# A change to a kernel

A Trainium2 kernel in raw Bass. Each change is traced through the code before it is run; then its result is given, and at the end why.

## The kernel

This version passes the check below. Parts that the changes do not touch are left out, as marked.

~~~python
import concourse.bass as bass
from concourse import mybir
from contextlib import ExitStack
F32 = mybir.dt.float32
F32R = mybir.dt.float32r
ACT = mybir.ActivationFunctionType
ALU = mybir.AluOpType
AX = mybir.AxisListType
P = 128
BANK = 512
HILO = 2
QK_BITES = 4
# ... lines 13 to 20 left out
def wait(eng, sem, value):
    if isinstance(value, int) and value <= 0:
        return
    eng.wait_ge(sem, value)
# ... lines 25 to 28 left out
def build_constants(nc, ctx):
    ident = ctx.enter_context(nc.sbuf_tensor("ident", [P, P], F32))
    ident_zeroed = ctx.enter_context(nc.semaphore("ident_zeroed"))
    ident_ready = ctx.enter_context(nc.semaphore("ident_ready"))
    passed = ctx.enter_context(nc.semaphore("passed"))
    return ident, ident_zeroed, ident_ready, passed
def build_attention(nc, x, xT_parts, Wq, Wk, Wv, o_dram, const, xT, qk_hi, qk_lo, early):
    B, _, _, KC, N = xT_parts.shape
    H, D, E = Wq.shape
    TILES = N // P
    HP = TILES
    CH = BANK // P
    PAIR_T = 2 * TILES
    IT_T = 2 * PAIR_T
    ITS = B * H // 4
# ... lines 44 to 48 left out
    T_PAIRS = TILES // 2
    GROUPS = B * T_PAIRS
    ASM = 12
    assert 2 * E == P and HP == 8 and SCALE == 0.125
    ident, ident_zeroed, ident_ready, _ = const
    FIRST_WORK = [("x^T", g) for g in range(T_PAIRS)] + [("bite", k) for k in range(QK_BITES)]
    rest = iter(range(T_PAIRS, GROUPS))
    FIRST_WORK += [("x^T", next(rest)) for _ in range(T_PAIRS)]
    for k in range(V_BITES):
        FIRST_WORK.append(("bite", QK_BITES + k))
        FIRST_WORK += [("x^T", next(rest)) for _ in range((GROUPS - 2 * T_PAIRS) // V_BITES)]
    with ExitStack() as ctx:
        def sb(name, shape, dt=F32):
            return ctx.enter_context(nc.sbuf_tensor(name, shape, dt))
        def sem(name):
            return ctx.enter_context(nc.semaphore(name))
        w_raw = sb("w_raw", [P, 2, KC, 2 * E])
        w_hi = sb("w_hi", [P, 2, KC, 2 * E], F32R)
        w_lo = sb("w_lo", [P, 2, KC, 2 * E], F32R)
        wv_raw = sb("wv_raw", [P, KC, 4 * E])
        wv_hi = sb("wv_hi", [P, KC, 4 * E], F32R)
        wv_lo = sb("wv_lo", [P, KC, 4 * E], F32R)
# ... lines 71 to 79 left out
        o_out = sb("o_out", [P, 2, TILES, 2 * E])
# ... lines 81 to 83 left out
        scores = [ctx.enter_context(nc.psum_tensor(f"scores{i}", [P, N], F32)) for i in range(2)]
        pT_ps = [ctx.enter_context(nc.psum_tensor(f"pT_ps{i}", [P, CH, P], F32)) for i in range(2)]
        av_ps = ctx.enter_context(nc.psum_tensor("av_ps", [P, BANK], F32))
        misc_ps = ctx.enter_context(nc.psum_tensor("misc_ps", [P, BANK], F32))
        x_tok = [buf.rearrange("p (t d) -> p t d", d=D)
                 for buf in (probs[:, :, :].rearrange("p a n -> p (a n)"),
                             o_out[:, :, :, :].rearrange("p a t e -> p (a t e)"))]
        def xT_place(b):
# ... lines 92 to 95 left out
            both = (pT_lo[:, b - 1].rearrange("p m n -> p (m n)")
                    .rearrange("p (a k n) -> p a k n", a=HILO, k=KC))
            return both[:, 0], both[:, 1]
        FIRST_BANKS = (misc_ps, av_ps)
        xT_ps = [bank[:, 0:BANK].rearrange("p (k n) -> p k n", k=KC) for bank in scores]
        x_in = [sem(f"x_in{b}") for b in range(B)]
# ... lines 102 to 104 left out
        xT_stored = [sem(f"xT_stored{b}") for b in range(B)]
# ... lines 106 to 145 left out
        def bites_before(it, pair, u):
            return bites_to(pair, it) + (V_BITES if pair == 0 else 0) + sum(x < u for x in BITE_SLOTS[pair])
        def v_view(bank):
            return bank[:, :].rearrange("p (m a h e) -> p a m h e", m=2, a=2, h=2)
# ... lines 150 to 153 left out
        def _(sp):
            def load_w(g, head):
                wait_then(sp, w_split, g, const[3])
                for i, w in enumerate((Wq, Wk)):
                    for k in range(KC):
# ... lines 159 to 161 left out
            def load_wv(it, head):
                wait_then(sp, wv_split, it, const[3])
                for k in range(KC):
# ... lines 165 to 222 left out
            def load_x(b):
                wait(sp, x_transposed, T_PAIRS * (b - 1))
                sp.dma_start(x_tok[b % 2], x[b].rearrange("(t p) d -> p t d", p=P)).then_inc(x_in[b], 16)
            load_x(0)
            load_w(0, 0)
            load_wv(0, 0)
            load_x(1)
            load_w(1, 2)
            load_x(2)
# ... lines 232 to 235 left out
            load_x(3)
            for b in (1, 2, 3, 0):
                store_xT(b)
            for b in range(B):
# ... lines 240 to 250 left out
            early.load_o(sp, 0)
            early.load_o(sp, 1)
            store_o(PAIRS - 1, 1, B - 1, H - 2)
            sp.wait_ge(o_stored, 16 * PAIRS)
        @block.gpsimd
        def _(pool):
# ... lines 257 to 274 left out
            pool.memset(ident[:, :], 0.0).then_inc(ident_zeroed, 1)
            pool.wait_ge(ident_zeroed, 1)
            pool.affine_select(out=ident[:, :], in_=ident[:, :], compare_op=ALU.not_equal, fill=1.0,
# ... lines 278 to 286 left out
        def _(pe):
# ... lines 288 to 290 left out
            def bite(g, k, of_it, bank):
                if k < QK_BITES:
# ... lines 293 to 295 left out
                    for n, (w, part) in enumerate(((w_hi, 0), (w_lo, 0), (w_hi, 1))):
                        for kc in range(KC):
                            last = pe.matmul(bank[:, :], w[:, i, kc, :], xT[:, part, kc, cols],
                                             start=(n == 0 and kc == 0), stop=(n == 2 and kc == KC - 1))
                else:
                    wait(pe, wv_split, of_it + 1)
                    for m in range(2):
                        mt = 2 * (k - QK_BITES) + m
                        for n, (w, part) in enumerate(((wv_hi, 0), (wv_lo, 0), (wv_hi, 1))):
                            for kc in range(KC):
                                last = pe.matmul(bank[:, m * 4 * E:(m + 1) * 4 * E],
                                                 xT[:, part, kc, mt * P:(mt + 1) * P], w[:, kc, :],
                                                 start=(n == 0 and kc == 0), stop=(n == 2 and kc == KC - 1))
                last.then_inc(bite_ready, 1)
            def score(it, tt):
                T = it * IT_T + tt
                pair, u = divmod(tt, PAIR_T)
                h, j = divmod(u, TILES)
# ... lines 314 to 318 left out
                for c in range(N // BANK):
                    cols = slice(c * BANK, (c + 1) * BANK)
                    pe.matmul(scores[tt % 2][:, cols], q, k_hh[:, par, h, cols], start=True, stop=False)
                    last = pe.matmul(scores[tt % 2][:, cols], q, k_ll[:, par, h, cols], start=False, stop=True)
                last.then_inc(scores_ready, 1)
            def slot(it, tt):
# ... lines 325 to 329 left out
                if exists(it, tt):
                    wait(pe, probs_ready, T + 1)
                    for half in range(2):
                        wait(pe, pT_lo_done, 2 * T + half - 1)
                        for m in range(CH):
                            mt = half * CH + m
                            last = pe.transpose(pT_ps[half][:, m, :], probs[:, tt % 2, mt * P:(mt + 1) * P],
                                                ident[:, :])
                        last.then_inc(pT_ready, 1)
                if (not first or tt >= CH) and exists(it, tt, -CH):
# ... lines 340 to 350 left out
                    for mt in (2 * part, 2 * part + 1):
                        v = v_st[:, 2 * vpar, mt, h].rearrange("p a e -> p (a e)")
                        pe.matmul(av_ps[:, :], v, pT_hi[:, cpar, mt, :], start=(mt == 0), stop=False)
                        last = pe.matmul(av_ps[:, :], v, pT_lo[:, cpar, mt, :], start=False, stop=(mt == HP - 1))
                    if part == CH - 1:
                        last.then_inc(av_ready, 1)
# ... lines 357 to 362 left out
                if tt % CH == 0 and (not first or tt >= 2 * CH) and exists(it, tt, -2 * CH):
# ... lines 364 to 370 left out
                    for m in range(CH):
                        last = pe.transpose(misc_ps[:, m * P:(m + 1) * P],
                                            oT[:, (tt // CH) % 2, m * P:(m + 1) * P], ident[:, :])
                    last.then_inc(fold_ready, 1)
            pe.wait_ge(ident_ready, 1)
            for kind, n in FIRST_WORK:
# ... lines 377 to 380 left out
                else:
# ... lines 382 to 384 left out
                    for t in range(2):
                        for k in range(KC):
                            last = pe.transpose(xT_ps[n % 2][:, k, t * P:(t + 1) * P],
                                                x_tok[b % 2][:, 2 * i + t, k * P:(k + 1) * P], ident[:, :])
                    last.then_inc(x_transposed, 1)
# ... lines 390 to 394 left out
        def _(act):
            def bite_hi(g, k, of_it, before, bank):
                wait(act, bite_ready, before + 1)
                if k < QK_BITES:
                    i, c = divmod(k, 2)
                    wait(act, qk_laid, 16 * ASM * g)
                    act.activation(qk_hi[:, i, c * BANK:(c + 1) * BANK], bank[:, :], ACT.Copy,
                                   scale=SCALE if i == 0 else 1.0).then_inc(bite_hi_done, 1)
                else:
                    wait(act, av_ready, 8 * of_it - 4)
                    wait(act, v_moved, 16 * of_it)
                    act.activation(v_part(k, 0), v_view(bank), ACT.Copy).then_inc(bite_hi_done, 1)
# ... lines 407 to 413 left out
            def slot(it, tt):
# ... lines 415 to 420 left out
                if tt % CH == 0 and (not first or tt >= 2 * CH) and exists(it, tt, -2 * CH):
# ... lines 422 to 424 left out
                    act.activation(oT[:, (tt // CH) % 2, :], av_ps[:, :], ACT.Copy).then_inc(oT_done, 1)
# ... lines 426 to 430 left out
                if exists(it, tt):
# ... lines 432 to 434 left out
                    for half in range(2):
                        wait(act, pT_ready, 2 * T + half + 1)
                        act.activation(pT_hi[:, (tt // CH) % 2, half * CH:(half + 1) * CH,
                                             (tt % CH) * P:(tt % CH + 1) * P],
                                       pT_ps[half][:, :, :], ACT.Copy).then_inc(pT_hi_done, 1)
            for kind, n in FIRST_WORK:
                if kind == "bite":
                    bite_hi(0, n, 0, n, FIRST_BANKS[n % 2])
                else:
                    b, i = divmod(n, T_PAIRS)
                    act.wait_ge(x_transposed, n + 1)
                    act.activation(xT_place(b)[0][:, :, i * 2 * P:(i + 1) * 2 * P], xT_ps[n % 2], ACT.Copy
# ... lines 447 to 450 left out
        def _(dve):
            def bite_lo(k, before, bank):
                wait(dve, bite_hi_done, before + 1)
                if k < QK_BITES:
                    i, c = divmod(k, 2)
                    cols = slice(c * BANK, (c + 1) * BANK)
                    dve.scalar_tensor_tensor(out=qk_lo[:, i, cols], in0=bank[:, :],
                                             scalar=SCALE if i == 0 else 1.0, in1=qk_hi[:, i, cols].bitcast(F32),
                                             op0=ALU.mult, op1=ALU.subtract).then_inc(bite_lo_done, 1)
                else:
                    dve.tensor_tensor(v_part(k, 1), v_view(bank), v_part(k, 0).bitcast(F32), ALU.subtract
# ... lines 462 to 467 left out
            def slot(it, tt):
# ... lines 469 to 474 left out
                if tt % CH == 1 and (not first or tt >= 2 * CH) and exists(it, tt, -2 * CH - 1):
# ... lines 476 to 483 left out
                    dve.tensor_reduce(o_sum[:, :, :], misc_ps[:, :].rearrange("p (m a e) -> p m e a", m=CH, a=2),
                                      AX.X, ALU.add).then_inc(fold_read, 1)
# ... lines 486 to 489 left out
                    dve.tensor_tensor(o_out[:, fpair, half * CH:(half + 1) * CH, h * E:(h + 1) * E],
                                      o_sum[:, :, :], inv_sum[:, :].rearrange("p (m a) -> p m a", a=1)
                                      .broadcast_to([P, CH, E]), ALU.mult).then_inc(o_done, 1)
# ... lines 493 to 515 left out
class ForProjection:
    RING = 3
    TILES = 2
    def __init__(self, nc, ctx, xT, qk_hi, qk_lo, o_dram, Wp):
        HE, D = Wp.shape
        CC = HE // P
# ... lines 522 to 527 left out
        self.o_tok = [qk_lo[:, i].bitcast(F32) for i in range(self.TILES)]
# ... lines 529 to 535 left out
    def load_o(self, sp, s):
        sp.dma_start(self.o_tok[s % self.RING], self.o_rows[s * P:(s + 1) * P, :]).then_inc(self.o_in[s % self.RING], 16)
    def split_wp_high(self, act):
        act.wait_ge(self.wp_in, 32)
        act.activation(self.wp_hi, self.wp_raw, ACT.Copy).then_inc(self.wp_hi_done, 1)
# ... lines 541 to 543 left out
class ExpertWeights:
    def __init__(self, nc, ctx, W1, W2):
        _, D, HID = W1.shape
        self.W1, self.W2 = W1, W2
        shapes = ([P, D // P, HID], [P, HID // P, D])
# ... lines 549 to 554 left out
    def load(self, sp, i, e):
        W = (self.W1, self.W2)[i]
        sp.dma_start(self.raw[i][:, :, :], W[e].rearrange("(k p) n -> p k n", p=P)).then_inc(self.loaded[i], 16)
    def split_high(self, act, i, e):
        act.wait_ge(self.loaded[i], 16 * (e + 1))
        act.activation(self.high[i][:, :, :], self.raw[i][:, :, :], ACT.Copy).then_inc(self.high_done[i], 1)
    def split_low(self, pool, i, e):
        pool.wait_ge(self.high_done[i], e + 1)
        pool.tensor_tensor(self.low[i][:, :, :], self.raw[i][:, :, :], self.high[i][:, :, :].bitcast(F32),
                           ALU.subtract).then_inc(self.split[i], 1)
def build_project_route(nc, o_dram, x, bp, ctx_in, conv_w, conv_b, Wg, x2, xe_dram, early, weights, const):
    B, N, D = x.shape
    HE = o_dram.shape[2]
    CC = HE // P
    S = ctx_in.shape[1]
    RATE = conv_w.shape[0]
    TILES = B * N // P
    TB = N // P
    HALF = N // 2
    TC = (S - RATE) // RATE + 1
    KC = D // P
    EX = Wg.shape[1]
    CAP = N // EX
    HT = HALF // P
    CT, CP = divmod(HALF - TC, P)
    MT, MP = divmod(N - S, P)
    SC = S - P * (TB - 1 - MT)
# ... lines 582 to 590 stand in the diff
    with ExitStack() as ctx:
        def sb(name, shape, dt=F32):
            return ctx.enter_context(nc.sbuf_tensor(name, shape, dt))
        def psum(name, shape):
            return ctx.enter_context(nc.psum_tensor(name, shape, F32))
        def sem(name):
            return ctx.enter_context(nc.semaphore(name))
        wp_hi, wp_lo, wp_split, o_in = early.wp_hi, early.wp_lo, early.wp_split, early.o_in
        bp_all = sb("bp_all", [P, D])
        eps = sb("eps", [P, 1])
        o_tok = early.o_tok + [sb("o_tok", [P, HE])[:, :]]
        oT_hi = sb("oT_hi", [P, LAG + 1, CC, P], F32R)
        oT_lo = sb("oT_lo", [P, LAG + 1, CC, P], F32R)
        x1 = sb("x1", [P, TILES, D])
        stats = sb("stats1", [P, 2, 6])
        moments = sb("moments1", [P, 2, 2])
        root = sb("root1", [P, 2])
        scale = sb("scale1", [P, 2])
# ... lines 609 to 615 stand in the diff
        scale2 = sb("scale2", [P, TB])
        before = sb("before", [P, P])
        ones = sb("ones", [P, P])
        rank = sb("rank", [P, EX])
        lower = sb("lower", [P, EX, EX])
        base = sb("base", [P, B, EX])
        logits = sb("logits", [P, TB, EX])
        top = sb("top", [P, TB])
        gates = sb("gates", [P, TB, EX])
# ... lines 625 to 640 left out
        inside = sb("inside", [P, TB, EX])
        kept = sb("kept", [P, TB, EX])
        row = sb("row", [P, TB])
        send_to = sb("send_to", [P, TILES], mybir.dt.uint32)
        oT_ps = [psum(f"oT_ps{i}", [P, CC, P]) for i in range(2)]
# ... lines 646 to 653 stand in the diff
        consts_set = sem("consts_set")
        x_in = [sem(f"x1_x_in{b}") for b in range(B)]
        xb_done = sem("xb_done")
        oT_ready = sem("oT_ready")
        oT_hi_done = sem("oT_hi_done")
        oT_lo_done = sem("oT_lo_done")
# ... lines 660 to 666 left out
        weights_in = sem("weights_in")
        moved = [sem(f"moved{b}") for b in range(B)]
        new_in = [sem(f"new_in{b}") for b in range(B)]
        old_cleared = sem("old_cleared")
        old_ready = sem("old_ready")
# ... lines 672 to 677 stand in the diff
        root2_done = sem("root2_done")
        x2_done = sem("x2_done")
        x2T_ready = sem("x2T_ready")
        x2T_done = sem("x2T_done")
        logits_ready = sem("logits_ready")
# ... lines 683 to 689 left out
        sent = sem("sent")
        block = ctx.enter_context(nc.Block())
        x1_b = x1[:, :, :].rearrange("p (b t) d -> p b t d", b=B)
        x2_b = x2[:, :, 0:D].rearrange("p (b t) d -> p b t d", b=B)
        MOVES = 4
# ... lines 695 to 726 stand in the diff
                                         ((slice(0, P - SM), HT, TB - 1), (slice(SM, P), HT + 1)),
                                         ((slice(P - SM, P), HT, TB - 2), (slice(0, SM), HT + 2))):
                            n = dst[2] - dst[1]
                            sp.dma_start(x2_b[dst[0], b, dst[1]:dst[2], :], x1_b[src[0], b, src[1]:src[1] + n, :]
                                         ).then_inc(moved[b], 16)
        @block.gpsimd
        def _(pool):
            pool.memset(eps[:, :], 1e-5).then_inc(consts_set, 1)
# ... lines 735 to 743 stand in the diff
                              allow_small_or_imprecise_dtypes=True).then_inc(consts_set, 1)
                    pool.iota(base[:, :, :], pattern=[[CAP, B], [B * CAP, EX]], base=0, channel_multiplier=0,
                              allow_small_or_imprecise_dtypes=True).then_inc(consts_set, 1)
                    pool.iota(x2[:, :, ID:ID + 1].bitcast(mybir.dt.uint32), pattern=[[P, TILES]], base=0,
                              channel_multiplier=1).then_inc(consts_set, 1)
# ... lines 749 to 752 left out
                    pool.affine_select(out=lower[:, :, :],
                                       in_=ones[:, 0:EX * EX].rearrange("p (e f) -> p e f", e=EX),
                                       compare_op=ALU.is_gt, fill=0.0, base=0, pattern=[[1, EX], [-1, EX]],
                                       channel_multiplier=0).then_inc(consts_set, 1)
# ... lines 757 to 815 stand in the diff
                    pe.matmul(logits_ps, ones[:, :], tiles_before[:, 0:TB, :], start=False, stop=True)
                    pe.matmul(total_ps, ones[:, :], tiles_before[:, TB, :], start=True,
                              stop=True).then_inc(count_ready, 1)
            for s in range(SLOTS):
                if s < TILES:
                    pe.wait_ge(o_in[s % RING], 16 * (s // RING + 1))
                    wait(pe, oT_lo_done, s - 1)
                    for c in range(CC):
# ... lines 824 to 831 stand in the diff
                        pe.wait_ge(wp_split, 1)
                    ring = tile % (LAG + 1)
                    pe.wait_ge(oT_lo_done, tile + 1)
                    wait(pe, z_done, tile - 1)
                    for n, (a, w) in enumerate(((oT_hi, wp_hi), (oT_hi, wp_lo), (oT_lo, wp_hi))):
                        for c in range(CC):
# ... lines 838 to 859 stand in the diff
                if s < TILES:
# ... lines 861 to 871 stand in the diff
                    act.wait_ge(moments_done, tile + 1)
                    act.activation(root[:, par:par + 1], moments[:, par, 1:2], ACT.Sqrt,
                                   bias=eps[:, :]).then_inc(root_done, 1)
        @block.vector
        def _(dve):
# ... lines 877 to 881 left out
            def spread(a):
                return a[:, :].rearrange("p (t a) -> p t a", a=1).broadcast_to([P, TB, EX])
            def over_tokens(a):
                return a[:, :].rearrange("p (a e) -> p a e", a=1).broadcast_to([P, TB, EX])
            def place_old(b):
                dve.wait_ge(old_ready, b + 1)
                dve.wait_ge(old_cleared, 1)
# ... lines 889 to 905 stand in the diff
                dve.wait_ge(stats2_done, TB * (b + 1))
                for t in range(TB):
                    dve.bn_aggr(moments2[:, t, :], stats2[:, t, :]).then_inc(moments2_done, 1)
            def norm(b):
                dve.wait_ge(root2_done, b + 1)
                step(dve.reciprocal(scale2[:, :], root2[:, :]))
                for t in range(TB):
# ... lines 913 to 919 stand in the diff
                step(dve.tensor_reduce(top[:, :], gates[:, :, :], AX.X, ALU.add))
                step(dve.reciprocal(inv[:, :], top[:, :]))
                step(dve.tensor_tensor(gates[:, :, :], gates[:, :, :], spread(inv), ALU.mult))
                step(dve.tensor_reduce(gate[:, :], gates[:, :, :], AX.X, ALU.max))
                step(dve.tensor_tensor(work[:, :, :], gates[:, :, :], spread(gate), ALU.is_ge))
                dve.wait_ge(consts_set, CONSTS)
                step(dve.tensor_tensor(work[:, :, :], work[:, :, :], over_tokens(rank), ALU.mult))
                step(dve.tensor_reduce(first[:, :], work[:, :, :], AX.X, ALU.max))
                step(dve.tensor_tensor(mask[:, :, :], over_tokens(rank), spread(first), ALU.is_equal))
                step(dve.memset(tiles_before[:, 0, :], 0.0))
                for t in range(1, TB + 1):
                    ins = dve.tensor_tensor(tiles_before[:, t, :], tiles_before[:, t - 1, :], mask[:, t - 1, :],
                                            ALU.add)
                    if t < TB:
                        step(ins)
                ins.then_inc(mask_done, 1)
            def find_rows(b):
                tiles = slice(b * TB, (b + 1) * TB)
                base_b = base[:, b, :].rearrange("p (a e) -> p a e", a=1).broadcast_to([P, TB, EX])
                dve.wait_ge(count_ready, b + 1)
                dve.tensor_scalar(taken[:, :], total_ps, float(CAP), None, ALU.min)
                dve.tensor_scalar(dropped[:, :, :], logits_ps, -float(CAP), 0.0, ALU.add, ALU.max)
                dve.tensor_tensor(number[:, :, :], logits_ps, base_b, ALU.add)
                step(dve.scalar_tensor_tensor(out=kept[:, :, :], in0=logits_ps, scalar=float(CAP),
                                              in1=mask[:, :, :], op0=ALU.is_lt, op1=ALU.mult))
                dve.sem_inc(count_read, 1)
                dve.tensor_scalar(spare[:, :], taken[:, :], -1.0, float(CAP), ALU.mult, ALU.add)
                dve.tensor_tensor(spare_row[:, :], taken[:, :], base[:, b, :], ALU.add)
                dve.tensor_reduce(dropped_before[:, :], dropped[:, :, :], AX.X, ALU.add)
                dve.tensor_reduce(keep[:, :], kept[:, :, :], AX.X, ALU.add)
                step(dve.tensor_tensor(work[:, :, :], number[:, :, :], kept[:, :, :], ALU.mult))
                dve.tensor_reduce(row[:, :], work[:, :, :], AX.X, ALU.add)
                dve.tensor_tensor(x2[:, tiles, GATE:GATE + 1], gate[:, :].rearrange("p (t a) -> p t a", a=1),
                                  keep[:, :].rearrange("p (t a) -> p t a", a=1), ALU.mult)
                step(dve.tensor_tensor(triangle[:, :, :], lower[:, :, :],
                                       spare[:, :].rearrange("p (a f) -> p a f", a=1).broadcast_to([P, EX, EX]),
                                       ALU.mult))
                step(dve.tensor_reduce(spare_before[:, :], triangle[:, :, :], AX.X, ALU.add))
# ... lines 958 to 960 left out
                step(dve.tensor_tensor(work[:, :, :], number[:, :, :], over_tokens(spare_row), ALU.add))
                step(dve.scalar_tensor_tensor(out=inside[:, :, :], in0=number[:, :, :], scalar=0.0,
                                              in1=inside[:, :, :], op0=ALU.is_ge, op1=ALU.mult))
                step(dve.tensor_tensor(work[:, :, :], work[:, :, :], inside[:, :, :], ALU.mult))
                step(dve.tensor_reduce(place[:, :], work[:, :, :], AX.X, ALU.add))
                step(dve.tensor_scalar(keep[:, :], keep[:, :], -1.0, 1.0, ALU.mult, ALU.add))
# ... lines 967 to 975 stand in the diff
                    ring = s % (LAG + 1)
                    dve.tensor_tensor(oT_lo[:, ring], oT_ps[s % 2][:, :, :], oT_hi[:, ring].bitcast(F32),
                                      ALU.subtract).then_inc(oT_lo_done, 1)
                tile = s - LAG - 1
                if 0 <= tile < TILES:
                    par = tile % 2
                    dve.wait_ge(root_done, tile + 1)
                    dve.reciprocal(scale[:, par:par + 1], root[:, par:par + 1]).then_inc(scale_done, 1)
# ... lines 984 to 998 stand in the diff
                    dve.wait_ge(y_ready, tile + 1)
                    dve.wait_ge(xb_done, tile // TB + 1)
                    dve.tensor_tensor(x1[:, tile, :], y_ps[par][:, :], x1[:, tile, :], ALU.add).then_inc(z_done, 1)
                    dve.wait_ge(z_done, tile + 1)
                    dve.bn_stats(stats[:, par, :], x1[:, tile, :]).then_inc(stats_done, 1)
                    dve.wait_ge(stats_done, tile + 1)
                    wait(dve, x1_done, tile - 1)
                    dve.bn_aggr(moments[:, par, :], stats[:, par, :]).then_inc(moments_done, 1)
def build_experts(nc, weights, xe_dram, out, const):
    EX, D, HID = weights.W1.shape
    B, N, _ = out.shape
    KC = D // P
    HC = HID // P
    ROWL = xe_dram.shape[1]
    ID, GATE = D, D + 1
    R = B * N // EX
    RT = R // P
    XE_RING = 3
    assert R == BANK
    ident = const[0]
    with ExitStack() as ctx:
        def sb(name, shape, dt=F32):
            return ctx.enter_context(nc.sbuf_tensor(name, shape, dt))
        def sem(name):
            return ctx.enter_context(nc.semaphore(name))
        def split_pair(name, shape):
            return sb(name + "_hi", shape, F32R), sb(name + "_lo", shape, F32R)
        w1, w2 = zip(weights.high, weights.low)
        w1_split, w2_split = weights.split
        xe = sb("xe", [P, XE_RING, RT, ROWL])
        xeT = split_pair("xeT", [P, KC, R])
        h_act = sb("h_act", [P, 2, R])
        h = split_pair("h", [P, HC, R])
        y = sb("y", [P, 2, RT, D])
        eps = sb("eps3", [P, 1])
        stats = sb("stats3", [P, 2, RT, 6])
# ... lines 1035 to 1037 left out
        xeT_ps = ctx.enter_context(nc.psum_tensor("xeT_ps", [P, KC, R], F32))
        h_ps = [ctx.enter_context(nc.psum_tensor(f"h_ps{i}", [P, R], F32)) for i in range(2)]
        y_ps = [ctx.enter_context(nc.psum_tensor(f"y_ps{i}", [P, D], F32)) for i in range(RT)]
# ... lines 1041 to 1062 left out
        LAST = HC - 1
        products = ((0, 0), (0, 1), (1, 0))
        @block.sync
        def _(sp):
# ... lines 1067 to 1072 left out
            for e in range(1, EX):
                sp.wait_ge(w1_split, e)
                weights.load(sp, 0, e)
                sp.wait_ge(w2_split, e)
                weights.load(sp, 1, e)
# ... lines 1078 to 1080 left out
        def _(pool):
            def split_w1(e):
                wait(pool, h_ready, HC * e)
                weights.split_low(pool, 0, e)
            def split_w2(e):
                wait(pool, y_ready, RT * e)
                weights.split_low(pool, 1, e)
# ... lines 1088 to 1104 left out
        def _(pe):
            def transpose_rows(e):
                pe.wait_ge(xe_in[e % XE_RING], 16 * (e // XE_RING + 1))
                wait(pe, xeT_done, e)
                for k in range(KC):
                    for t in range(RT):
                        last = pe.transpose(xeT_ps[:, k, t * P:(t + 1) * P], xe[:, e % XE_RING, t, k * P:(k + 1) * P],
                                            ident[:, :])
                last.then_inc(xeT_ready, 1)
            transpose_rows(0)
            for e in range(EX):
                pe.wait_ge(xeT_done, e + 1)
                pe.wait_ge(w1_split, e + 1)
                for c in range(HC):
                    n = e * HC + c
                    wait(pe, gelu_done, n - 1)
                    for i, (a, b) in enumerate(products):
                        for k in range(KC):
                            last = pe.matmul(h_ps[n % 2][:, :], w1[a][:, k, c * P:(c + 1) * P], xeT[b][:, k, :],
                                             start=(i == 0 and k == 0), stop=(i == 2 and k == KC - 1))
                    last.then_inc(h_ready, 1)
# ... lines 1126 to 1129 left out
                for chunks in (range(LAST), range(LAST, HC)):
                    pe.wait_ge(h_done, HC * e + chunks[-1] + 1)
                    for t in range(RT):
                        for c in chunks:
                            for i, (a, b) in enumerate(products):
                                last = pe.matmul(y_ps[t][:, :], h[a][:, c, t * P:(t + 1) * P], w2[b][:, c, :],
                                                 start=(c == 0 and i == 0), stop=(c == LAST and i == 2))
                        if chunks[-1] == LAST:
                            last.then_inc(y_ready, 1)
        @block.scalar
        def _(act):
            def split_w1(e):
                wait(act, h_ready, HC * e)
                weights.split_high(act, 0, e)
            def split_w2(e):
                wait(act, y_ready, RT * e)
                weights.split_high(act, 1, e)
            def rows_high(e):
                act.wait_ge(xeT_ready, e + 1)
                wait(act, h_ready, HC * e)
                act.activation(xeT[0][:, :, :], xeT_ps[:, :, :], ACT.Copy).then_inc(xeT_hi_done, 1)
# ... lines 1151 to 1172 left out
        def _(dve):
# ... lines 1174 to 1178 left out
            def add_rows(e):
                for t in range(RT):
# ... lines 1181 to 1183 left out
                    dve.scalar_tensor_tensor(out=y[:, e % 2, t, :], in0=y_ps[t][:, :], scalar=rows[:, GATE:GATE + 1],
                                             in1=rows[:, 0:D], op0=ALU.mult, op1=ALU.add).then_inc(z_done, 1)
                for t in range(RT):
                    dve.wait_ge(z_done, RT * e + t + 1)
                    dve.bn_stats(stats[:, e % 2, t, :], y[:, e % 2, t, :]).then_inc(stats_done, 1)
                wait(dve, out_done, RT * (e - 1))
                for t in range(RT):
                    dve.wait_ge(stats_done, RT * e + t + 1)
                    dve.bn_aggr(moments[:, e % 2, t, :], stats[:, e % 2, t, :]).then_inc(moments_done, 1)
            def norm(e):
                dve.wait_ge(root_done, e + 1)
                dve.reciprocal(scale[:, e % 2, :], root[:, e % 2, :]).then_inc(scale_done, 1)
                dve.wait_ge(scale_done, e + 1)
                for t in range(RT):
                    dve.tensor_scalar(y[:, e % 2, t, :], y[:, e % 2, t, :], moments[:, e % 2, t, 0:1],
                                      scale[:, e % 2, t:t + 1], ALU.subtract, ALU.mult).then_inc(out_done, 1)
            rows_low(0)
            for e in range(EX):
# ... lines 1202 to 1211 left out
                if e > 0:
                    norm(e - 1)
                add_rows(e)
            norm(EX - 1)
def build(nc, x, ctx_in, Wq, Wk, Wv, Wp, bp, conv_w, conv_b, Wg, W1, W2, out):
    B, N, D = x.shape
    H, _, E = Wq.shape
    HID = W1.shape[2]
    TILES = B * N // P
    ROWL = D + 4
    xT_parts = nc.dram_tensor("xT_parts", [B, P, HILO, D // P, N], F32, kind="Internal").ap()
    o_dram = nc.dram_tensor("o_tokens", [B, N, H * E], F32, kind="Internal").ap()
    xe_dram = nc.dram_tensor("expert_rows", [B * N, ROWL], F32, kind="Internal").ap()
    with ExitStack() as ctx:
        const = build_constants(nc, ctx)
        xT = ctx.enter_context(nc.sbuf_tensor("xT", [P, HILO, D // P, N], F32R))
# ... lines 1228 to 1231 left out
        weights = ExpertWeights(nc, ctx, W1, W2)
        with nc.sbuf_tensor("x2", [P, TILES, ROWL], F32) as x2:
            build_project_route(nc, o_dram, x, bp, ctx_in, conv_w, conv_b, Wg, x2, xe_dram, early, weights, const)
        build_experts(nc, weights, xe_dram, out, const)
_INS = ['x', 'ctx_1024', 'L0_attn_Wq', 'L0_attn_Wk', 'L0_attn_Wv', 'L0_attn_Wp', 'L0_attn_bp',
        'L0_xattn_conv_w', 'L0_xattn_conv_b', 'L0_ffn_Wg', 'L0_ffn_W1', 'L0_ffn_W2']
def kernel(**inputs):
# ... lines 1239 to 1244 left out
    for name in _INS:
        a = _np.ascontiguousarray(inputs[name])
        arrays[f"in_{name}_dram"] = a
        args.append(nc.dram_tensor(f"in_{name}_dram", a.shape, _mybir.dt.from_np(a.dtype), kind="ExternalInput").ap())
    shape = inputs['x'].shape
    args.append(nc.dram_tensor("out_dram", shape, _mybir.dt.float32, kind="ExternalOutput").ap())
# ... lines 1251 to 1253 left out
~~~

## The check

Each version is built for the chip and then run in the instruction-level simulator with its race detector on. The run must end, and the outputs must be finite and agree with the reference within bounds. A version can fail by a data race, a semaphore race, a deadlock, NaN or inf, wrong values, a read of memory that it has not written, or a refusal by the build. The simulator fills memory that was never written with NaN and refuses most reads of bytes that still belong to an earlier tile.

## Change 1, to the kernel above

~~~diff
--- before.py
+++ after.py
@@ -582,9 +582,11 @@
     SM = S % P
     RING = early.RING
     LAG = 2
-    STAGES = 14
-    SLOTS = TILES + STAGES
-    MOVE, OLD, COMP, NORM, X2T, GATES, PLACES = 3, 4, 5, 5, 8, 12, 13
+    STEADY = dict(move=3, old=4, comp=5, stats=5, norm=6, x2T=8, gates=12, places=13)
+    LAST = dict(old=1, comp=2, move=2, stats=3, norm=4, x2T=5, gates=7, places=8)
+    SLOTS = TILES + LAST["places"] + 1
+    GROUP = {b: 2 for b in range(B - 1)}
+    GROUP[B - 1] = 4
     assert CT == HT - 1 and MT == TB - 2 and CP + TC == P and SC + MP == P and S == P + SM and MP + SM == P
     ident, _, _, _ = const
     ID, GATE = D, D + 1
@@ -609,7 +611,7 @@
         cw = sb("cw", [P, RATE, KC, D])
         wg = sb("wg", [P, KC, EX])
         old_T = sb("old_T", [P, RATE, KC, P])
-        x2T = sb("x2T", [P, 2, KC, P])
+        x2T = sb("x2T", [P, 4, KC, P])
         stats2 = sb("stats2", [P, TB, 6])
         moments2 = sb("moments2", [P, TB, 2])
         root2 = sb("root2", [P, TB])
@@ -646,8 +648,16 @@
         y_ps = [psum(f"y1_ps{i}", [P, D]) for i in range(2)]
         wide_ps = psum("wide_ps", [P, 2, KC, P])
         thin_ps = psum("thin_ps", [P, BANK])
-        old_ps = wide_ps[:, :, :, :].rearrange("p a k n -> p (a k n)").rearrange("p (k n) -> p k n", k=KC)
-        comp_ps = wide_ps[:, 0].rearrange("p k n -> p (k n)")
+        def old_ps(b):
+            bank = oT_ps[0][:, 0:4] if b == B - 1 else wide_ps[:, :, :, :].rearrange("p a k n -> p (a k) n")
+            return bank.rearrange("p a n -> p (a n)").rearrange("p (k n) -> p k n", k=KC)
+        def comp_ps(b):
+            bank = oT_ps[0][:, 4:6] if b == B - 1 else wide_ps[:, 0]
+            return bank.rearrange("p k n -> p (k n)")
+        def x2T_ps(b):
+            if b == B - 1:
+                return oT_ps[1][:, :, :].rearrange("p (a k) n -> p a k n", k=KC)
+            return wide_ps[:, :, :, :]
         logits_ps = thin_ps[:, 0:TB * EX].rearrange("p (t e) -> p t e", t=TB)
         total_ps = thin_ps[:, TB * EX:(TB + 1) * EX]
         bp_in = sem("bp_in")
@@ -672,6 +682,7 @@
         old_placed = sem("old_placed")
         comp_ready = sem("comp_ready")
         sum_done = sem("sum_done")
+        half_sum_done = sem("half_sum_done")
         comp_added = sem("comp_added")
         stats2_done = sem("stats2_done")
         moments2_done = sem("moments2_done")
@@ -695,32 +706,46 @@
         NEW = 3
         CONSTS = 8
         def stages(s):
-            return [(b, s - TB * (b + 1)) for b in range(B) if 0 <= s - TB * (b + 1) < STAGES]
+            found = []
+            for b in range(B):
+                for name, k in (LAST if b == B - 1 else STEADY).items():
+                    groups = TB // GROUP[b] if name == "x2T" else 1
+                    i = s - TB * (b + 1) - k
+                    if 0 <= i < groups:
+                        found.append((b, name, i))
+            return found
+        def groups_before(b, i):
+            return sum(TB // GROUP[c] for c in range(b)) + i
         @block.sync
         def _(sp):
             def load_o(s):
                 wait(sp, oT_ready, s - RING + 1)
                 sp.dma_start(o_tok[s % RING], early.o_rows[s * P:(s + 1) * P, :]).then_inc(o_in[s % RING], 16)
-            load_o(2)
-            for b in range(B):
+            def load_x(b):
                 sp.dma_start(x1_b[:, b], x[b].rearrange("(t p) d -> p t d", p=P)).then_inc(x_in[b], 16)
-                if b == 0:
-                    sp.dma_start(bp_all[:, :], bp.rearrange("(a n) -> a n", a=1).broadcast_to([P, D])
-                                 ).then_inc(bp_in, 16)
-            sp.dma_start(cw[:, :, :, :], conv_w.rearrange("r (k p) d -> p r k d", p=P)).then_inc(weights_in, 16)
-            sp.dma_start(wg[:, :, :], Wg.rearrange("(k p) e -> p k e", p=P)).then_inc(weights_in, 16)
-            for b in range(B):
+            def load_new(b):
                 sp.dma_start(x2_b[CP:P, b, CT, :], conv_b.rearrange("(a n) -> a n", a=1).broadcast_to([TC, D])
                              ).then_inc(new_in[b], 16)
                 sp.dma_start(x2_b[MP:P, b, MT, :], ctx_in[b, 0:SC, :]).then_inc(new_in[b], 16)
                 sp.dma_start(x2_b[:, b, TB - 1, :], ctx_in[b, SC:S, :]).then_inc(new_in[b], 16)
-            for i in range(2):
-                weights.load(sp, i, 0)
+            load_o(2)
+            load_x(0)
+            sp.dma_start(bp_all[:, :], bp.rearrange("(a n) -> a n", a=1).broadcast_to([P, D])).then_inc(bp_in, 16)
             for s in range(SLOTS):
                 if s + RING < TILES:
                     load_o(s + RING)
-                for b, k in stages(s):
-                    if k == MOVE:
+                if s == 1:
+                    sp.dma_start(cw[:, :, :, :], conv_w.rearrange("r (k p) d -> p r k d", p=P)
+                                 ).then_inc(weights_in, 16)
+                    sp.dma_start(wg[:, :, :], Wg.rearrange("(k p) e -> p k e", p=P)).then_inc(weights_in, 16)
+                if s % TB == 3 and s // TB + 1 < B:
+                    load_x(s // TB + 1)
+                if s % TB == 5 and s // TB < B:
+                    load_new(s // TB)
+                if s in (TB, TB + 2):
+                    weights.load(sp, (s - TB) // 2, 0)
+                for b, name, _ in stages(s):
+                    if name == "move":
                         sp.wait_ge(x1_done, TB * (b + 1))
                         for dst, src in (((slice(0, P - TC), 0, HT), (slice(TC, P), 0)),
                                          ((slice(P - TC, P), 0, HT - 1), (slice(0, TC), 1)),
@@ -735,9 +760,11 @@
             pool.memset(ones[:, :], 1.0).then_inc(consts_set, 1)
             pool.wait_ge(bp_in, 16)
             bias = bp_all[:, :].rearrange("p (a d) -> p a d", a=1).broadcast_to([P, TB, D])
-            for b in range(B):
+            def add_bias(b):
                 pool.wait_ge(x_in[b], 16)
                 pool.tensor_tensor(x1_b[:, b], x1_b[:, b], bias, ALU.add).then_inc(xb_done, 1)
+            for b in range(2):
+                add_bias(b)
                 if b == 0:
                     pool.memset(old_T[:, :, :, :], 0.0).then_inc(old_cleared, 1)
                     pool.iota(rank[:, :], pattern=[[-1, EX]], base=EX, channel_multiplier=0,
@@ -757,59 +784,62 @@
             for b in range(B):
                 pool.wait_ge(new_in[b], 16 * NEW)
                 pool.wait_ge(moved[b], 16 * MOVES)
-                for t in range(0, TB, 2):
+                for t in range(0, HT if b == B - 1 else TB, 2):
                     pool.tensor_tensor(x2_b[:, b, t:t + 2], x2_b[:, b, t:t + 2], x1_b[:, b, t:t + 2], ALU.add
                                        ).then_inc(sum_done, 1)
+                if b + 2 < B:
+                    add_bias(b + 2)
                 for c in ([b - 1] if b > 0 else []) + ([b] if b == B - 1 else []):
-                    if c == B - 1:
-                        for i in range(2):
-                            weights.split_low(pool, i, 0)
                     pool.wait_ge(rows_ready, c + 1)
                     for t in range(c * TB, (c + 1) * TB):
                         pool.indirect_dma_start(
                             out=xe_dram[:, :], out_offset=bass.IndirectOffsetOnAxis(ap=send_to[:, t:t + 1], axis=0),
                             in_=x2[:, t, :], in_offset=None).then_inc(sent, 16)
+                if b == B - 2:
+                    for i in range(2):
+                        weights.split_low(pool, i, 0)
             pool.wait_ge(sent, 16 * TILES)
         @block.tensor
         def _(pe):
-            def transposes(b, k):
-                if k == OLD:
+            def transposes(b, name, i):
+                if name == "old":
                     pe.wait_ge(x1_done, TB * b + HT + 2)
-                    wait(pe, x2T_done, TB // 2 * b)
+                    if b == B - 1:
+                        pe.wait_ge(oT_lo_done, TILES)
+                    else:
+                        wait(pe, x2T_done, groups_before(b, 0))
                     for kc in range(KC):
                         for t in range(2):
-                            last = pe.transpose(old_ps[:, kc, t * P:(t + 1) * P],
+                            last = pe.transpose(old_ps(b)[:, kc, t * P:(t + 1) * P],
                                                 x1_b[:, b, HT + t, kc * P:(kc + 1) * P], ident[:, :])
                     last.then_inc(old_ready, 1)
-                if k == COMP:
+                if name == "comp":
                     pe.wait_ge(weights_in, 32)
                     pe.wait_ge(old_placed, b + 1)
                     for r in range(RATE):
                         for kc in range(KC):
-                            last = pe.matmul(comp_ps, old_T[:, r, kc, :], cw[:, r, kc, :],
+                            last = pe.matmul(comp_ps(b), old_T[:, r, kc, :], cw[:, r, kc, :],
                                              start=(r == 0 and kc == 0), stop=(r == RATE - 1 and kc == KC - 1))
                     last.then_inc(comp_ready, 1)
-                i = k - X2T
-                if 0 <= i < TB // 2:
+                if name == "x2T":
                     pe.wait_ge(comp_added, b + 1)
-                    pe.wait_ge(x2_done, TB * b + 2 * i + 2)
-                    wait(pe, x2T_done, TB // 2 * b + i)
-                    for t in range(2):
+                    wait(pe, x2T_done, groups_before(b, i))
+                    for t in range(GROUP[b]):
+                        pe.wait_ge(x2_done, TB * b + GROUP[b] * i + t + 1)
                         for kc in range(KC):
-                            last = pe.transpose(wide_ps[:, t, kc, :],
-                                                x2_b[:, b, 2 * i + t, kc * P:(kc + 1) * P], ident[:, :])
+                            last = pe.transpose(x2T_ps(b)[:, t, kc, :],
+                                                x2_b[:, b, GROUP[b] * i + t, kc * P:(kc + 1) * P], ident[:, :])
                     last.then_inc(x2T_ready, 1)
-            def products(b, k):
-                i = k - X2T
-                if 0 <= i < TB // 2:
-                    pe.wait_ge(x2T_done, TB // 2 * b + i + 1)
+            def products(b, name, i):
+                if name == "x2T":
+                    pe.wait_ge(x2T_done, groups_before(b, i) + 1)
                     wait(pe, count_read, b)
-                    for t in range(2):
+                    for t in range(GROUP[b]):
                         for kc in range(KC):
-                            last = pe.matmul(logits_ps[:, 2 * i + t, :], x2T[:, t, kc, :], wg[:, kc, :],
+                            last = pe.matmul(logits_ps[:, GROUP[b] * i + t, :], x2T[:, t, kc, :], wg[:, kc, :],
                                              start=(kc == 0), stop=(kc == KC - 1))
                     last.then_inc(logits_ready, 1)
-                if k == GATES:
+                if name == "gates":
                     pe.wait_ge(consts_set, CONSTS)
                     pe.wait_ge(mask_done, b + 1)
                     pe.matmul(logits_ps, before[:, :], mask[:, :, :], start=True, stop=False)
@@ -824,8 +854,8 @@
                         last = pe.transpose(oT_ps[s % 2][:, c, :], o_tok[s % RING][:, c * P:(c + 1) * P],
                                             ident[:, :])
                     last.then_inc(oT_ready, 1)
-                for b, k in stages(s):
-                    transposes(b, k)
+                for stage in stages(s):
+                    transposes(*stage)
                 tile = s - LAG
                 if 0 <= tile < TILES:
                     if tile == 0:
@@ -838,22 +868,21 @@
                             last = pe.matmul(y_ps[tile % 2][:, :], a[:, ring, c, :], w[:, c, :],
                                              start=(n == 0 and c == 0), stop=(n == 2 and c == CC - 1))
                     last.then_inc(y_ready, 1)
-                for b, k in stages(s):
-                    products(b, k)
+                for stage in stages(s):
+                    products(*stage)
         @block.scalar
         def _(act):
             act.wait_ge(consts_set, 1)
-            def stage(b, k):
-                if k == NORM:
+            def stage(b, name, i):
+                if name == "stats":
                     act.wait_ge(moments2_done, TB * (b + 1))
                     act.activation(root2[:, :], moments2[:, :, 1], ACT.Sqrt, bias=eps[:, :]).then_inc(root2_done, 1)
-                i = k - X2T
-                if 0 <= i < TB // 2:
-                    n = TB // 2 * b + i
+                if name == "x2T":
+                    n = groups_before(b, i)
                     act.wait_ge(x2T_ready, n + 1)
                     wait(act, logits_ready, n)
-                    act.activation(x2T[:, :, :, :], wide_ps[:, :, :, :], ACT.Copy).then_inc(x2T_done, 1)
-                if k == GATES:
+                    act.activation(x2T[:, 0:GROUP[b], :, :], x2T_ps(b), ACT.Copy).then_inc(x2T_done, 1)
+                if name == "gates":
                     act.wait_ge(shifted, b + 1)
                     act.activation(gates[:, :, :], logits[:, :, :], ACT.Exp).then_inc(exp_done, 1)
             for s in range(SLOTS):
@@ -861,11 +890,10 @@
                     act.wait_ge(oT_ready, s + 1)
                     wait(act, y_ready, s - LAG)
                     act.activation(oT_hi[:, s % (LAG + 1)], oT_ps[s % 2][:, :, :], ACT.Copy).then_inc(oT_hi_done, 1)
-                for b, k in stages(s):
-                    stage(b, k)
-                if s == TILES + LAG:
-                    for i in range(2):
-                        weights.split_high(act, i, 0)
+                for b_name_i in stages(s):
+                    stage(*b_name_i)
+                if s in (2 * TB + 4, 2 * TB + 6):
+                    weights.split_high(act, (s - 2 * TB - 4) // 2, 0)
                 tile = s - LAG
                 if 0 <= tile < TILES:
                     par = tile % 2
@@ -889,17 +917,24 @@
                 wait(dve, comp_ready, b)
                 for kc in range(KC):
                     last = dve.tensor_copy(old_T[:, :, kc, CP:P],
-                                           old_ps[:, kc, 0:TC * RATE].rearrange("p (t r) -> p r t", r=RATE))
+                                           old_ps(b)[:, kc, 0:TC * RATE].rearrange("p (t r) -> p r t", r=RATE))
                 last.then_inc(old_placed, 1)
             def norm_stats(b):
+                if b == B - 1:
+                    dve.wait_ge(new_in[b], 16 * NEW)
+                    dve.wait_ge(moved[b], 16 * MOVES)
+                    dve.tensor_tensor(x2_b[:, b, HT:], x2_b[:, b, HT:], x1_b[:, b, HT:], ALU.add
+                                      ).then_inc(half_sum_done, 1)
                 dve.wait_ge(sum_done, TB // 2 * b + CT // 2 + 1)
                 dve.wait_ge(comp_ready, b + 1)
-                dve.tensor_tensor(x2_b[:, b, CT, :], comp_ps, x2_b[:, b, CT, :], ALU.add
+                dve.tensor_tensor(x2_b[:, b, CT, :], comp_ps(b), x2_b[:, b, CT, :], ALU.add
                                   ).then_inc(comp_added, 1)
                 wait(dve, x2_done, TB * b)
                 for t in [t for t in range(TB) if t != CT] + [CT]:
                     if t == CT:
                         dve.wait_ge(comp_added, b + 1)
+                    elif b == B - 1 and t >= HT:
+                        dve.wait_ge(half_sum_done, 1)
                     else:
                         dve.wait_ge(sum_done, TB // 2 * b + t // 2 + 1)
                     dve.bn_stats(stats2[:, t, :], x2_b[:, b, t, :]).then_inc(stats2_done, 1)
@@ -913,7 +948,7 @@
                     dve.tensor_scalar(x2_b[:, b, t, :], x2_b[:, b, t, :], moments2[:, t, 0:1],
                                       scale2[:, t:t + 1], ALU.subtract, ALU.mult).then_inc(x2_done, 1)
             def choose(b):
-                dve.wait_ge(logits_ready, TB // 2 * (b + 1))
+                dve.wait_ge(logits_ready, groups_before(b + 1, 0))
                 step(dve.tensor_reduce(top[:, :], logits_ps, AX.X, ALU.max))
                 dve.tensor_tensor(logits[:, :, :], logits_ps, spread(top), ALU.subtract).then_inc(shifted, 1)
                 dve.wait_ge(exp_done, b + 1)
@@ -967,9 +1002,10 @@
                 step(dve.tensor_tensor(place[:, :], place[:, :], keep[:, :], ALU.mult))
                 step(dve.tensor_tensor(row[:, :], row[:, :], place[:, :], ALU.add))
                 dve.tensor_copy(send_to[:, tiles], row[:, :]).then_inc(rows_ready, 1)
+            steps_of = dict(old=place_old, stats=norm_stats, norm=norm, gates=choose)
             for s in range(SLOTS):
-                for b, k in stages(s):
-                    if k == PLACES:
+                for b, name, _ in stages(s):
+                    if name == "places":
                         find_rows(b)
                 if s < TILES:
                     dve.wait_ge(oT_hi_done, s + 1)
@@ -984,15 +1020,9 @@
                     dve.wait_ge(scale_done, tile + 1)
                     dve.tensor_scalar(x1[:, tile, :], x1[:, tile, :], moments[:, par, 0:1],
                                       scale[:, par:par + 1], ALU.subtract, ALU.mult).then_inc(x1_done, 1)
-                for b, k in stages(s):
-                    if k == OLD:
-                        place_old(b)
-                    elif k == NORM:
-                        norm_stats(b)
-                    elif k == NORM + 1:
-                        norm(b)
-                    elif k == GATES:
-                        choose(b)
+                for b, name, _ in stages(s):
+                    if name in steps_of:
+                        steps_of[name](b)
                 tile = s - LAG
                 if 0 <= tile < TILES:
                     par = tile % 2
~~~

### Trace

1. Hunks in diff order.
- Stage numbers become the `STEADY`/`LAST` dicts; `SLOTS`; `GROUP` = 2,2,2,4.
- `x2T` grows from 2 to 4 tiles.
- `old_ps`, `comp_ps` and `x2T_ps` become functions; the last batch uses `oT_ps[0]` and `oT_ps[1]`.
- New semaphore `half_sum_done`.
- `stages` yields (b, name, i); `groups_before` is added; the SP loads are spread over slots; moves go by name.
- Pool: `add_bias` split up, last batch sums only `HT` tiles, `split_low` moved.
- PE: `old`, `comp`, `x2T`, `gates` by name, new counts.
- ACT: same, with `split_high` moved to slots 20 and 22.
- DVE: `place_old`, `norm_stats` with a half sum, `choose` count, dispatch by `steps_of`.

2. Shapes. `o_tok` over `qk_lo[:, i]` has N = 1024 columns, so CC = 8. KC = 2 (`xT_ps` splits 512 into k by 256) and D = 256. TILES = 4·8 = 32, HT = 4 and the assert gives CT = 3. R = 512 gives EX = 8. `oT_ps[0][:, 0:4]` is 512 fp32, one bank, seen as 2×256. `oT_ps[0][:, 4:6]` is 256 fp32 in the next bank. `oT_ps[1]` becomes [P,4,2,128]. All match their producers, and each matmul or transpose output stays within a bank.

3. Slots. b=0: move 11, old 12, comp/stats 13, norm 14, x2T 16–19, gates 20, places 21. b=2: move 27, old 28, comp/stats 29, norm 30, x2T 32–35, gates 36, places 37. b=3 (base 32): old 33, comp/move 34, stats 35, norm 36, x2T 37 and 38, gates 39, places 40. `SLOTS` = 32+8+1 = 41, so slot 40 runs.

4. Can the last `old` overwrite an oT tile still being read, or read x1 early? PE at slot 33 waits `x1_done` ≥ 24+4+2 = 30, tiles 0–29; tile 29 is normalised in DVE slot 32. It also waits `oT_lo_done` ≥ 32, and DVE's low part waits `oT_hi_done`, so both readers of both oT banks are finished. DVE slot 33 normalises tile 30 first, whose `y_ready` 31 came in PE slot 32, then `place_old(3)` waits `old_ready` 4. PE then does tile 31. No cycle.

5. Does `comp(3)` collide with DVE? It waits `old_placed` 4 and writes the other bank of `oT_ps[0]`. DVE reads it after `comp_ready` 4, and nothing in PE writes that tensor afterwards. `old_T` is rewritten only after `wait(dve, comp_ready, 3)`, so comp(2) is done reading.

6. Are the shared `wide_ps` uses still ordered for b<3? `old(2)` waits `x2T_done` ≥ groups_before(2,0) = 8, the copies of b=0 and b=1. comp(2) waits `old_placed` 3. x2T(2,0) waits `comp_added` 3 and `x2T_done` 8. Batch 3 never writes `wide_ps`, so its overlap with x2T(2) in slots 33–35 is harmless.

7. x2T for batch 3. groups_before(3,0) = 12, total 14. PE slot 37 waits `comp_added` 4, `x2T_done` 12 and `x2_done` 25, 26, 27, 28; DVE norms t in order 0..7, so each value names its tile. Slot 38 waits `x2T_done` 13 and `x2_done` 29..32. ACT waits `x2T_ready` 13, `logits_ready` 12, then copies [P,4,2,128] into `x2T[:, 0:4]`. The Trainium skill (Advanced Engine Details and Errata) says one instruction may read several PSUM banks. For b<3, `x2T[:, 0:2]` matches `wide_ps`.

8. Do the logits of batch 3 overwrite counts of batch 2? Products at slot 37 wait `count_read` 3, which DVE gives in `find_rows(2)` at the start of slot 37. That needs `count_ready` 3 from PE slot 36, which needs `mask_done` 3 from `choose(2)` in DVE slot 36, which needs `logits_ready` 12 (PE slot 35) and `exp_done` 3 (ACT slot 36). `choose(2)` precedes `norm(3)` in slot 36, and PE waits for norm(3) only in slot 37. No cycle. `choose(3)` waits groups_before(4,0) = 14, matching PE slot 38; `mask` and `gates` are rewritten at slot 39, after find_rows(2).

9. Sum counts. Pool gives `sum_done` 12 for three batches, plus t=0 and t=2 of batch 3: 14. DVE waits 12+3//2+1 = 14 for CT, and 13 or 14 for t<4. For t = 4..7 it waits `half_sum_done` 1. The branch order sends t=3 to `comp_added`. No wait exceeds 14.

10. Is the half sum ordered with its inputs? DVE waits `new_in[3]` ≥ 48 and `moved[3]` ≥ 64, the full totals of three and four DMAs, each batch with its own semaphore. The Trainium skill (DMA: Bandwidth & Descriptors) says only the full count means all data landed. The moves follow SP's `x1_done` ≥ 32, so the x1 tiles are complete as well. Pool writes x2 tiles 0–3, DVE tiles 4–7: disjoint. Both operands start at partition 0, so no cross-quadrant input arises. bn_stats waits the half sum's own completion, which satisfies the DVE read-after-write rule.

11. Can Pool starve a batch? `add_bias(0)`, constants, then `add_bias(1)` waits the load at SP slot 3. The printed constants sit inside b == 0, ahead of that wait. Is batch 1 late? DVE first needs `xb_done` 2 at slot 10. Loop b=0 waits `new_in[0]` (slot 5) and `moved[0]` (slot 11), then `add_bias(2)` waits `x_in[2]`, issued at slot 11 before that slot's moves. DVE needs it at slot 18. Loop b=1 waits the moves of slot 19, then `add_bias(3)`, loaded at slot 19 and needed at slot 26; it precedes the scatter's `rows_ready` 1 (slot 21). Loop b=2 sums before waiting `rows_ready` 2, given at the start of DVE slot 29, so norm_stats(2) is not blocked. Loop b=3 sums before waiting 3 and 4.

12. SP slot loads: x at 3, 11, 19 (27 excluded); new rows at 5, 13, 21, 29, each before its batch's Pool or DVE wait. cw and wg at slot 1 reach 32 before comp. SP's slot s load waits `oT_ready` s+1, which PE produces from its own slot s. No later SP item is needed for that.

13. Weights: loads i=0, 1 at slots 8 and 10. ACT `(s - 20)//2` gives 0 and 1 at slots 20 and 22, each waiting `loaded`. Pool's `split_low` after b = 2 waits `high_done` 1. Each is issued once, as before, so the counters entering the expert block are unchanged. The constructor receives neither `xT` nor `qk_hi`, so those projection buffers cannot back the weights; its allocation lines are left out.

14. `stats2`, `moments2` and `root2` for batch 3: norm_stats waits `x2_done` 24, after norm(2) consumed `moments2` and `root2` (`bn_aggr` in norm_stats(2) had consumed `stats2` before it), and norm(2) followed `root2_done` 3, after ACT read `moments2`. ACT rewrites `root2` after `moments2_done` 32. `x2_done` totals 32.

15. Space: `x2T` grows by 2048 bytes a partition. RATE and HID are not printed, so the total cannot be formed; the growth is small. One semaphore is added.

16. Weighing. No fault was found. The riskiest new access is batch 3's transposes and products in the former oT banks, closed by `pe.wait_ge(oT_lo_done, TILES)` and PE's program order; next is the DVE half sum, closed by the full `moved[b]` and `new_in[b]` waits. What remains is SBUF space and unseen lines. The forecast is that the version passes.

Verdict before the run: it passes the check (chance of passing: 87 in 100).

### Result

The version passed the check.

## Why change 1 passed

A near version deadlocked:

~~~text
DeadlockException: Deadlock detected!
simulate(): machine quiescent with 43 timeline(s) still parked — deadlock:
  core 0 I-5860: parked on SemWait { wait: SyncWait { sync_type: semaphore, id: 158, ant_name: Some("oT_ready"), wait_mode: sem_ge_imm, wait_value: Some(17), wait_reg: None }, receive_overhead_ns: 0 }
  core 0 I-5927: parked on SemWait { wait: SyncWait { sync_type: semaphore, id: 156, ant_name: Some("x1_x_in3"), wait_mode: sem_ge_imm, wait_value: Some(16), wait_reg: None }, receive_overhead_ns: 35 }
[cut]
~~~

From that version to this one:

~~~diff
--- before.py
+++ after.py
@@ -761,7 +761,9 @@
             pool.wait_ge(bp_in, 16)
             bias = bp_all[:, :].rearrange("p (a d) -> p a d", a=1).broadcast_to([P, TB, D])
-            for b in range(B):
+            def add_bias(b):
                 pool.wait_ge(x_in[b], 16)
                 pool.tensor_tensor(x1_b[:, b], x1_b[:, b], bias, ALU.add).then_inc(xb_done, 1)
+            for b in range(2):
+                add_bias(b)
                 if b == 0:
                     pool.memset(old_T[:, :, :, :], 0.0).then_inc(old_cleared, 1)
@@ -786,4 +788,6 @@
                     pool.tensor_tensor(x2_b[:, b, t:t + 2], x2_b[:, b, t:t + 2], x1_b[:, b, t:t + 2], ALU.add
                                        ).then_inc(sum_done, 1)
+                if b + 2 < B:
+                    add_bias(b + 2)
                 for c in ([b - 1] if b > 0 else []) + ([b] if b == B - 1 else []):
                     pool.wait_ge(rows_ready, c + 1)
~~~

The easiest place to break was Pool's wait on `x_in[b]` against the x loads, which now happen inside SP's slot loop. `if s % TB == 3 and s // TB + 1 < B` issues `load_x(3)` at slot 19. What keeps it safe is `for b in range(2)` together with `if b + 2 < B: add_bias(b + 2)`, placed after that batch's sums, so Pool issues `sum_done` for batch 0 before it waits for `x_in[2]`, and for batch 1 before it waits for `x_in[3]`.

The near version ran the bias loop over `range(B)` first. Pool parked on `x1_x_in3` ≥ 16, as the message shows, and never gave `sum_done`. Recounted from the code, DVE then stops in `norm_stats(0)` at slot 13, before that slot's tile 11, so `z_done` stays at 11. PE at slot 15 needs `z_done` 12 for tile 13. `oT_ready` stays at 16, and SP at slot 16 waits for 17 to load token tile 19, as the message shows. Slot 19 is never reached.

The rule comes from the code: each queue is served in order, so a wait must not sit ahead of work its own signal depends on. The message prints only the two ends; the middle links are likely, from the recount.

On a chip. No chip run of this version is shown, and a pass in the simulator leaves that open.

The trace in hindsight. The forecast was right. Step 11 decided it: it followed Pool through `add_bias(2)` and `add_bias(3)` against SP slots 11 and 19 and DVE slots 18 and 26, and it put the `moved` waits of batches 0 and 1 ahead of those bias adds; it named the sums only for batches 2 and 3, as coming before the `rows_ready` waits. Step 16 ranked the reused oT banks as riskiest, while the near version broke at the place of step 11, which was already closed. Step 13 leaned on allocation lines that are left out, step 11 partly on unprinted constants, and step 15 could form no space total; the pass settles the build's space and the unseen lines for the simulator only.

To carry over. When up-front loads are moved into a slot loop paced by other engines, check every queue that waits for them: work that the pacing engines need must be issued ahead of the wait for a later slot's load.
